# A change to a kernel

A Trainium2 kernel in Tile. Each change is traced through the code before it is run; then its result is given, and at the end why.

## The reference

~~~python
import numpy as np
import jax
import jax.numpy as jnp
def _softmax(x, axis=-1):
    return jax.nn.softmax(x, axis=axis)
def _gelu(x):
    return jax.nn.gelu(x, approximate=True)
def _silu(x):
    return jax.nn.silu(x)
def _sigmoid(x):
    return jax.nn.sigmoid(x)
def _layernorm(x, axis=-1, eps=1e-05):
    m = jnp.mean(x, axis=axis, keepdims=True)
    v = jnp.var(x, axis=axis, keepdims=True)
    return (x - m) / jnp.sqrt(v + eps)
def _scatter_add(tgt, idx, src, axis=0):
    return tgt.at[idx].add(src)
def _segment_sum(src, seg, n):
    return jax.ops.segment_sum(src, seg, n)
kernel_name = 'mk_gnn_preln_d1_gnn_r16_5f8bbf'
def setup_inputs(seed: int=0):
    np.random.seed(seed)
    _w = jnp.asarray
    def _rec_inputs():
        import jax
        import jax.numpy as jnp
        _gk = jax.random.key(seed)
        x = -0.0006008 + 1.001 * jax.random.normal(jax.random.fold_in(_gk, 1), (6250, 256), jnp.float32)
        src = jax.random.randint(jax.random.fold_in(_gk, 2), (100000,), 0, 6250, jnp.int32)
        dst = jnp.minimum((6250 * jax.random.uniform(jax.random.fold_in(_gk, 3), (100000,)) ** 2.0).astype(jnp.int32), 99999)
        _o = jnp.argsort(dst, stable=True)
        src = src[_o]
        dst = dst[_o]
        return (x, src, dst)
    x, src, dst = _rec_inputs()
    def _L0_gnn_setup():
        import jax, jax.numpy as jnp
        import numpy as np
        N_NODES = 625
        N_EDGES = 20000
        IN_F, HID_F, OUT_F = (256, 512, 256)
        def _glorot(key, shape):
            lim = np.sqrt(6.0 / (shape[0] + shape[1]))
            return jax.random.uniform(key, shape, jnp.float32, -lim, lim)
        def _sage_mean(h, src, dst, n, deg, W_self, W_neigh, b):
            msum = jax.ops.segment_sum(h[src], dst, num_segments=n)
            h_neigh = msum / jnp.clip(deg, 1.0)[:, None]
            return h @ W_self + h_neigh @ W_neigh + b
        def _sage_pool(h, src, dst, n, deg, W_pool, b_pool, W_self, W_neigh, b):
            hp = jax.nn.relu(h @ W_pool + b_pool)
            hmax = jax.ops.segment_max(hp[src], dst, num_segments=n)
            hmax = jnp.where(deg[:, None] > 0, hmax, 0.0)
            return h @ W_self + hmax @ W_neigh + b
        def _sage_gcn(h, src, dst, n, deg, W_neigh, b):
            msum = jax.ops.segment_sum(h[src], dst, num_segments=n)
            h_neigh = (msum + h) / (deg + 1.0)[:, None]
            return h_neigh @ W_neigh + b
        key = jax.random.key(seed)
        ks = jax.random.split(key, 16)
        inp = {'features': jax.random.normal(ks[0], (N_NODES, IN_F), jnp.float32), 'edge_src': jax.random.randint(ks[1], (N_EDGES,), 0, N_NODES, jnp.int32), 'edge_dst': jax.random.randint(ks[2], (N_EDGES,), 0, N_NODES, jnp.int32), 'W1_self': _glorot(ks[3], (IN_F, HID_F)), 'W1_neigh': _glorot(ks[4], (IN_F, HID_F)), 'b1': jnp.zeros((HID_F,), jnp.float32), 'W2_pool': _glorot(ks[5], (HID_F, HID_F)), 'b2_pool': jnp.zeros((HID_F,), jnp.float32), 'W2_self': _glorot(ks[6], (HID_F, HID_F)), 'W2_neigh': _glorot(ks[7], (HID_F, HID_F)), 'b2': jnp.zeros((HID_F,), jnp.float32), 'W3_neigh': _glorot(ks[8], (HID_F, HID_F)), 'b3': jnp.zeros((HID_F,), jnp.float32), 'W4_self': _glorot(ks[9], (HID_F, HID_F)), 'W4_neigh': _glorot(ks[10], (HID_F, HID_F)), 'b4': jnp.zeros((HID_F,), jnp.float32), 'W_fc': _glorot(ks[11], (HID_F, OUT_F)), 'b_fc': jnp.zeros((OUT_F,), jnp.float32)}
        return inp
    _L0_gnn_all = _L0_gnn_setup()
    _L0_gnn_in = {k: v for k, v in _L0_gnn_all.items() if k in ('W1_self', 'W1_neigh', 'b1', 'W2_pool', 'b2_pool', 'W2_self', 'W2_neigh', 'b2', 'W3_neigh', 'b3', 'W4_self', 'W4_neigh', 'b4', 'W_fc', 'b_fc')}
    del _L0_gnn_all
    return {'x': x, 'src': src, 'dst': dst, 'L0_gnn_W1_self': _L0_gnn_in['W1_self'], 'L0_gnn_W1_neigh': _L0_gnn_in['W1_neigh'], 'L0_gnn_b1': _L0_gnn_in['b1'], 'L0_gnn_W2_pool': _L0_gnn_in['W2_pool'], 'L0_gnn_b2_pool': _L0_gnn_in['b2_pool'], 'L0_gnn_W2_self': _L0_gnn_in['W2_self'], 'L0_gnn_W2_neigh': _L0_gnn_in['W2_neigh'], 'L0_gnn_b2': _L0_gnn_in['b2'], 'L0_gnn_W3_neigh': _L0_gnn_in['W3_neigh'], 'L0_gnn_b3': _L0_gnn_in['b3'], 'L0_gnn_W4_self': _L0_gnn_in['W4_self'], 'L0_gnn_W4_neigh': _L0_gnn_in['W4_neigh'], 'L0_gnn_b4': _L0_gnn_in['b4'], 'L0_gnn_W_fc': _L0_gnn_in['W_fc'], 'L0_gnn_b_fc': _L0_gnn_in['b_fc']}
def reference(x, src, dst, L0_gnn_W1_self, L0_gnn_W1_neigh, L0_gnn_b1, L0_gnn_W2_pool, L0_gnn_b2_pool, L0_gnn_W2_self, L0_gnn_W2_neigh, L0_gnn_b2, L0_gnn_W3_neigh, L0_gnn_b3, L0_gnn_W4_self, L0_gnn_W4_neigh, L0_gnn_b4, L0_gnn_W_fc, L0_gnn_b_fc):
    import jax
    import jax.numpy as jnp
    def _L0_gnn_ref(features, edge_src, edge_dst, W1_self, W1_neigh, b1, W2_pool, b2_pool, W2_self, W2_neigh, b2, W3_neigh, b3, W4_self, W4_neigh, b4, W_fc, b_fc):
        import jax, jax.numpy as jnp
        import numpy as np
        N_NODES = 625
        N_EDGES = 20000
        IN_F, HID_F, OUT_F = (256, 512, 256)
        def _glorot(key, shape):
            lim = np.sqrt(6.0 / (shape[0] + shape[1]))
            return jax.random.uniform(key, shape, jnp.float32, -lim, lim)
        def _sage_mean(h, src, dst, n, deg, W_self, W_neigh, b):
            msum = jax.ops.segment_sum(h[src], dst, num_segments=n)
            h_neigh = msum / jnp.clip(deg, 1.0)[:, None]
            return h @ W_self + h_neigh @ W_neigh + b
        def _sage_pool(h, src, dst, n, deg, W_pool, b_pool, W_self, W_neigh, b):
            hp = jax.nn.relu(h @ W_pool + b_pool)
            hmax = jax.ops.segment_max(hp[src], dst, num_segments=n)
            hmax = jnp.where(deg[:, None] > 0, hmax, 0.0)
            return h @ W_self + hmax @ W_neigh + b
        def _sage_gcn(h, src, dst, n, deg, W_neigh, b):
            msum = jax.ops.segment_sum(h[src], dst, num_segments=n)
            h_neigh = (msum + h) / (deg + 1.0)[:, None]
            return h_neigh @ W_neigh + b
        n = features.shape[0]
        deg = jax.ops.segment_sum(jnp.ones(edge_dst.shape[0], features.dtype), edge_dst, num_segments=n)
        h = _sage_mean(features, edge_src, edge_dst, n, deg, W1_self, W1_neigh, b1)
        h = _sage_pool(h, edge_src, edge_dst, n, deg, W2_pool, b2_pool, W2_self, W2_neigh, b2)
        h = _sage_gcn(h, edge_src, edge_dst, n, deg, W3_neigh, b3)
        h = _sage_mean(h, edge_src, edge_dst, n, deg, W4_self, W4_neigh, b4)
        return h @ W_fc + b_fc
    h = jnp.maximum(_layernorm(x, axis=-1), 0.0)
    x = x + _L0_gnn_ref(h, src, dst, L0_gnn_W1_self, L0_gnn_W1_neigh, L0_gnn_b1, L0_gnn_W2_pool, L0_gnn_b2_pool, L0_gnn_W2_self, L0_gnn_W2_neigh, L0_gnn_b2, L0_gnn_W3_neigh, L0_gnn_b3, L0_gnn_W4_self, L0_gnn_W4_neigh, L0_gnn_b4, L0_gnn_W_fc, L0_gnn_b_fc)
    return x
_drawn_inputs = setup_inputs
def setup_inputs(seed=0):
    import zlib
    import numpy as np
    out = dict(_drawn_inputs(seed))
    spreads = {'L0_gnn_b1': (0.0, 0.1),
     'L0_gnn_b2_pool': (0.0, 0.1),
     'L0_gnn_b2': (0.0, 0.1),
     'L0_gnn_b3': (0.0, 0.1),
     'L0_gnn_b4': (0.0, 0.1),
     'L0_gnn_b_fc': (0.0, 0.1)}
    factors = {}
    for name, (base, spread) in spreads.items():
        noise = np.random.default_rng([zlib.crc32(name.encode()), seed]).standard_normal(out[name].shape)
        drawn = base * np.exp(spread * noise) if base else spread * noise
        out[name] = jnp.asarray(drawn.astype(out[name].dtype))
    for name, factor in factors.items():
        out[name] = (out[name] * factor).astype(out[name].dtype)
    return out
~~~

## The kernel

This version passes the check below. Parts that the changes do not touch are left out, as marked.

~~~python
import math
from contextlib import ExitStack
import concourse.bass as bass
import concourse.tile as tile
from concourse import mybir
from concourse.masks import make_identity
from concourse._compat import with_exitstack
F32 = mybir.dt.float32
BF16 = mybir.dt.bfloat16
F16 = mybir.dt.float16
F8 = mybir.dt.float8e4
I32 = mybir.dt.int32
AF = mybir.ActivationFunctionType
ALU = mybir.AluOpType
AX = mybir.AxisListType
PSUM = bass.MemoryType.PSUM
DRAM = bass.MemoryType.DRAM
P = 128
EPS = 1e-5
PAD = 8191
G = 4
BLOCKS = (52, 100, 220, 180, 130, 100)
# ... lines 23 to 33 stand in the diff
def _edges_between(lo, hi, E, N):
    p = math.sqrt(min(hi, N) / N) - math.sqrt(lo / N)
    return E * p + Z_SIGMA * math.sqrt(E * p * (1.0 - p))
@with_exitstack
def kernel_body(ctx, tc, *aps):
    nc = tc.nc
    keep = ctx.enter_context(tc.tile_pool(name="keep", bufs=1))
    bad = keep.tile([P, 8 + MERGED], F32, name="bad")
    nc.vector.memset(bad, 0.0)
    fast_path(tc, bad, *aps)
    with tc.tile_pool(name="fl", bufs=1) as fp, tc.tile_pool(name="flp", bufs=1, space=PSUM) as pp:
        worst = fp.tile([P, 1], F32, name="worst")
        nc.vector.tensor_reduce(worst, bad, AX.X, ALU.max)
        ones = fp.tile([P, P], F32, name="ones_f")
        nc.vector.memset(ones, 1.0)
        pw = pp.tile([P, 1], F32, name="pw_f")
        nc.tensor.matmul(pw, ones, worst, start=True, stop=True)
        odd = fp.tile([P, 1], F32, name="odd")
        nc.vector.tensor_scalar(odd, pw, 1.0, None, op0=ALU.min)
        oddI = fp.tile([P, 1], I32, name="oddI")
        nc.vector.tensor_copy(oddI, odd)
        general = nc.values_load(oddI[:1, :1], min_val=0, max_val=1)
    with tc.If(general > 0):
        general_path(tc, *aps)
@with_exitstack
def fast_path(
    ctx, tc, bad, x, src, dst,
    W1_self, W1_neigh, b1, W2_pool, b2_pool, W2_self, W2_neigh, b2,
    W3_neigh, b3, W4_self, W4_neigh, b4, W_fc, b_fc, out,
):
    nc = tc.nc
    N, FI = x.shape
    E = src.shape[0]
    FH = W1_self.shape[1]
    FO = W_fc.shape[1]
    NT = (N + P - 1) // P
    NFULL = N // P
    NREM = N - NFULL * P
    NP = NT * P
    T = (E + P - 1) // P
    EP = T * P
    KI = FI // P
    KH = FH // P
    LG = 7
    assert NT % LG == 0 and FO == FI and 2 * FO == FH and E % 16 == 0 and sum(BLOCKS) == T
    JR = (T + P - 1) // P
    EX = JR * P * P
    NG = (T + G - 1) // G
    g_of = []
    for d in range(NT):
        m, s = _edges_below(d * P, E, N)
        m1, s1 = _edges_below((d + 1) * P, E, N)
        g0 = int(max(0.0, m - s) // (G * P)) if d else 0
        g1 = NG - 1 if d == NT - 1 else min(NG - 1, int((m1 + s1) // (G * P)))
        g_of.append((g0, g1))
    JC = g_of[HUB[0]][0] * G // P
    offs = [0]
    for tb in BLOCKS:
        offs.append(offs[-1] + tb * P)
    NB = len(BLOCKS)
    b_of = []
    for d in range(NT):
        m, s = _edges_below(d * P, E, N)
        m1, s1 = _edges_below((d + 1) * P, E, N)
        lo, hi = max(0.0, m - s) if d else 0.0, m1 + s1
        bl = [b for b in range(NB) if offs[b + 1] > lo and (offs[b] < hi or b == 0)]
        if d == NT - 1 and NB - 1 not in bl:
            bl.append(NB - 1)
        b_of.append((bl[0], bl[-1]))
    H1, H3, H4 = HUB
    WT = P // WIN
    NW = WT * H4
    assert H1 <= H3 <= H4 and NW + 1 <= 3 * P
    k_of = [math.ceil(_edges_between(w * WIN, (w + 1) * WIN, E, N) / P) for w in range(NW)]
    assert all(p >= q for p, q in zip(k_of, k_of[1:]))
    row_of, spans = {}, []
    nrow = 0
    for w0, w1_ in ((0, WT * H1), (WT * H1, NW)):
        for k in range(k_of[w0]):
            n = sum(1 for w in range(w0, w1_) if k_of[w] > k)
# ... lines 114 to 118 left out
    RB = nrow // P
# ... lines 120 to 127 left out
    tab_a = dram.tile([H4, P, NT, P // 2], BF16, name="tab_a")
# ... lines 129 to 136 left out
    with tc.tile_pool(name="pads", bufs=1) as pp:
# ... lines 138 to 174 left out
    at = 0
    for g0, g1 in g_of:
        m_at.append(at)
        at += g1 - g0 + 1
# ... lines 179 to 183 left out
    def bank(pool, tag, name, shape=None, bufs=None):
        t = pool.tile([P, FH], F32, tag=tag, name=name, **({"bufs": bufs} if bufs else {}))
        if shape is None:
            return t
        n = math.prod(shape)
# ... lines 189 to 234 left out
    def merged(*lists):
        keyed = [((i + 1.0) / len(l), n, i, f) for n, l in enumerate(lists)
                 for i, f in enumerate(l)]
        return [f for _, _, _, f in sorted(keyed, key=lambda v: v[:3])]
    def build(d, A, keys, pool, psb):
        sk, mk, r0 = keys
        work = []
        for w in range(d * WT, (d + 1) * WT):
            hold = {}
            for k in range(k_of[w]):
                r = row_of[w, k] - r0
                hots = {}
                def hot(r=r, hots=hots):
                    t = pool.tile([P, P], BF16, name="ht", bufs=3)
                    nc.scalar.activation(t, iota_b, AF.Abs, bias=sk[:, r : r + 1])
                    hots[0] = pool.tile([P, P], BF16, name="hs", bufs=LOOK + 3)
                    nc.scalar.activation(hots[0], t, AF.Relu, bias=one, scale=-1.0)
                    hots[1] = pool.tile([P, NT * WIN], BF16, name="hm", bufs=LOOK + 3)
                    nc.vector.tensor_scalar(hots[1], iota_w, mk[:, r : r + 1], None,
                                            op0=ALU.is_equal)
                def run(k=k, w=w, hots=hots, hold=hold):
                    if k == 0:
                        hold[0] = bank(psb, "pb", "pb", (NT * WIN,))
                    nc.tensor.matmul(hold[0], hots[0], hots[1], start=(k == 0),
                                     stop=(k == k_of[w] - 1))
                    if k == k_of[w] - 1:
                        c = (w % WT) * WIN
                        nc.scalar.copy(A[:, :, c : c + WIN],
                                       hold[0].rearrange("p (s c) -> p s c", c=WIN),
                                       saturate=True)
                        if w % WT == WT - 1:
                            nc.sync.dma_start(tab_a[d], A.bitcast(BF16))
                work.append((hot, run))
        return work
    LOOK = 4
    class Hub:
        def __init__(self, work=()):
            self.work, self.hot_at = [], []
            self.done = 0
            self.hot = 0
            self.passed = 0
            self.add(work)
        def add(self, work):
            for w in work:
                if isinstance(w, tuple):
                    self.hot_at.append(len(self.work))
                else:
                    w = (None, w)
                self.work.append(w)
        def left(self):
            return len(self.work) - self.done
        def advance(self, to):
            while self.done < min(to, len(self.work)):
                if self.work[self.done][0]:
                    self.passed += 1
                while self.hot < min(self.passed + LOOK, len(self.hot_at)):
                    self.work[self.hot_at[self.hot]][0]()
                    self.hot += 1
                self.work[self.done][1]()
                self.done += 1
    def sums(pool, psg, table, F, srcT, keyT, jb, h, done, deep, hub, wait=0, counts=0, todo=()):
# ... lines 296 to 313 left out
        for g in range(g_of[h][0], NG):
            pg = bank(psg, "pg", "pg", (F + counts,))
            n = min(G, T - g * G)
            for k in range(n):
# ... lines 318 to 329 left out
                at = j - j0 + 1
                if at > wait:
                    hub.advance(math.ceil(len(hub.work) * (at - wait) / (T - j0 - wait)))
                if todo and next(todo[0], None) is None:
                    todo.pop(0)
            for d in range(h, NT):
# ... lines 336 to 345 left out
                if g == g1:
                    todo.append(done(d, acc.pop(d)))
        while todo:
            for _ in todo.pop(0):
                pass
    def dense(ss, block, rows, F, psd, done, extra=0):
        hold = {}
        def run(s):
# ... lines 354 to 362 left out
            if s == ss[-1]:
                done(hold[0])
# ... lines 365 to 382 left out
    def segments():
# ... lines 384 to 393 left out
        for _ in range(8):
# ... lines 395 to 423 left out
    for d in range(H1, NT):
# ... lines 425 to 435 left out
    RB1 = -(-(max(row_of[w, k] for w in range(WT * H1) for k in range(k_of[w])) + 1) // P) * P
    sk1 = w1pool.tile([P, RB1], F32, name="sk1")
    mk1 = w1pool.tile([P, RB1], F32, name="mk1")
    with ExitStack() as pro:
# ... lines 440 to 537 left out
        has = ep.tile([1, NW], F32, name="hasw")
        nc.vector.tensor_sub(has, starts[:1, 1 : NW + 1], starts[:1, :NW])
        nc.vector.tensor_tensor(has, has, room, op=ALU.is_gt)
# ... lines 541 to 561 left out
        def window_rows(b):
            got = []
            for flat in (dflat, sflat):
# ... lines 565 to 569 left out
                got.append(t)
            f = ep.tile([P, 2, P], F32, name="wrowf", bufs=2)
            nc.vector.tensor_scalar(f[:, 0, :], got[0], atF[:, b, 1:2], None, op0=ALU.subtract)
            nc.vector.tensor_copy(f[:, 1, :], got[1])
# ... lines 574 to 606 left out
        def tail_keys():
# ... lines 608 to 628 left out
            for d in range(H1, NT):
# ... lines 630 to 648 left out
            lo = g_of[H1][0] * G - JC * P
# ... lines 650 to 664 left out
        for b in range(RB1 // P):
            window_rows(b)
        window_keys(0, RB1)
        nc.vector.tensor_copy(sk1, sk[:, :RB1])
        nc.vector.tensor_copy(mk1, mk[:, :RB1])
        for g in range(NT // LG):
# ... lines 671 to 674 left out
            if RB1 // P + g < RB:
                window_rows(RB1 // P + g)
        for _ in steps:
            pass
        tail_keys()
        window_keys(RB1, RB * P)
        nc.sync.dma_start(stash_k[:, 0, :], sk)
        nc.sync.dma_start(stash_k[:, 1, :], mk)
    with ExitStack() as on:
# ... lines 684 to 686 left out
        psb = on.enter_context(tc.tile_pool(name="psb1", bufs=2, space=PSUM))
        psd = on.enter_context(tc.tile_pool(name="psd1", bufs=2, space=PSUM))
        wk = on.enter_context(tc.tile_pool(name="fl1", bufs=2))
# ... lines 690 to 722 left out
        As = [wk.tile([P, NT, P], F8, name=f"A{i}", bufs=1) for i in range(2)]
        keys = (sk1, mk1, 0)
        todo = []
        builds = [build(d, As[d % 2], keys, wk, psb) for d in range(H1)]
        denses = [dense(range(NT), lambda s, A=As[d % 2]: A[:, s, :], h0_row, FI, psd,
                        lambda acc, d=d: todo.append(done1(d, acc)), extra=1)
                  for d in range(H1)]
        work = list(builds[0])
        first = len(work)
        for d in range(H1):
            work += merged(denses[d], builds[d + 1]) if d + 1 < H1 else denses[d]
        hub = Hub(work)
        hub.advance(first)
        todo.append(segments())
        sums(wk, psg, tab_h, FI, srcT, keyT, JC * P, H1, done1, 14, hub, counts=1, todo=todo)
    layer1.close()
    def node_rows(pool, psm):
# ... lines 740 to 756 left out
        d1, has = t(), t()
        nc.vector.tensor_scalar(d1, deg, 1.0, None, op0=ALU.add)
        nc.vector.reciprocal(rgcn, d1)
        nc.vector.tensor_scalar(has, deg, 0.0, None, op0=ALU.is_gt)
# ... lines 761 to 787 left out
        for k in range(4):
            over = t()[:1, :]
            nc.vector.memset(over, 0.0)
            if k % 2:
                nc.vector.tensor_tensor(over[:, H1 : NT - 1], lim[:, k, H1 : NT - 1],
                                        beg[:1, H1 + 1 :], op=ALU.is_lt)
            else:
                nc.vector.tensor_tensor(over[:, H1:], lim[:, k, H1:], beg[:1, H1:], op=ALU.is_gt)
            nc.vector.tensor_reduce(bad[:1, 4 + k : 5 + k], over, AX.X, ALU.max)
    span3 = ctx.enter_context(tc.tile_pool(name="span3", bufs=1))
    jb = g_of[H3][0] * G
# ... lines 799 to 802 left out
    acc3 = [span3.tile([P, FH], F32, name=f"acc3_{d}") for d in range(H3)]
# ... lines 804 to 810 left out
    with tc.tile_pool(name="fl2c", bufs=1) as ck, ExitStack() as late:
        pst = late.enter_context(tc.tile_pool(name="pst2", bufs=2, space=PSUM))
        psm = late.enter_context(tc.tile_pool(name="psm2", bufs=2, space=PSUM))
        psd = late.enter_context(tc.tile_pool(name="psd2", bufs=2, space=PSUM))
        psb = late.enter_context(tc.tile_pool(name="psb2", bufs=2, space=PSUM))
# ... lines 816 to 819 left out
        skR = ck.tile([P, RB * P - RB1], F32, name="skR")
        mkR = ck.tile([P, RB * P - RB1], F32, name="mkR")
        nc.scalar.dma_start(skR, stash_k[:, 0, RB1:])
        nc.scalar.dma_start(mkR, stash_k[:, 1, RB1:])
        keepT = ck.tile([P, NB, P], F32, name="keepTf")
        contT = ck.tile([P, NB, P], F32, name="contTf")
        xmore = late.enter_context(tc.tile_pool(name="xrows2", bufs=3))
# ... lines 827 to 836 left out
                                        op=ALU.is_equal)
                nc.vector.tensor_tensor(contT[:, b, 1:], rows[:, 0, 1:], rl[:, : P - 1],
                                        op=ALU.is_equal)
                for v in (keepT, contT):
                    nc.vector.memset(v[:, b, 0:1], 0.0)
                yield
        def products2(wp):
            wfc = load_w(wp, W_fc, KH, FO, "wfcf")
            b1c, b2c, b3c, b4c = (load_col(wp, b, f"col{i}")
                                  for i, b in enumerate((b1, b2, b3, b4)))
            bfc = load_row(wp, b_fc, FO, "bfcf")
            B4 = wp.tile([P, KH, FH], F32, name="B4f")
            V = wp.tile([P, KH, FH], F32, name="Vf")
            us = wp.tile([P, KH, FH], F32, name="usf")
            b4r = wp.tile([P, FO], F32, name="b4rf")
            b2r = wp.tile([P, FH], F32, name="b2rf")
            def prod(w, rhs, put):
                return product(wp, pst, psm, w, rhs, put)
            yield from prod(W4_self, wfc, B4[:, :, :FO])
            yield from prod(W4_neigh, wfc, B4[:, :, FO:])
            yield from prod(W3_neigh, B4, V)
            yield from prod(W2_neigh, V, un)
            yield from prod(W2_self, V, us)
            yield from prod(W1_self, us, usA)
            yield from prod(W1_neigh, us, usB)
            yield from bias_rows(psm, b1c, us, prow)
            yield from bias_rows(psm, b2c, V, b2r)
            nc.vector.tensor_add(prow, prow, b2r)
            yield from bias_rows(psm, b4c, wfc, b4r, bfc)
            yield from bias_rows(psm, b3c, B4, qrow)
            nc.vector.tensor_add(qrow[:, :FO], qrow[:, :FO], b4r)
        wk = late.enter_context(tc.tile_pool(name="fl2", bufs=2))
        top = late.enter_context(ExitStack())
        wpool = top.enter_context(tc.tile_pool(name="fw2", bufs=1))
        def carry(b, last):
            pt = bank(pst, "pt", "ptcf")
            for k in range(KH):
                nc.tensor.transpose(pt[:, k * P : (k + 1) * P], last[:, k * P : (k + 1) * P], ident)
            yield
            cT = wk.tile([P, KH, P], F32, name="cTf", bufs=1)
            for k in range(KH):
                seg = wk.tile([P, P + 1], F32, name="segf", bufs=2)
                nc.vector.memset(seg[:, 0:1], 0.0)
                nc.vector.tensor_tensor_scan(
                    seg[:, 1:], keepT[:, b, :], pt[:, k * P : (k + 1) * P], 0.0,
                    op0=ALU.mult, op1=ALU.max,
                )
                nc.vector.tensor_mul(cT[:, k, :], seg[:, :P], contT[:, b, :])
            yield
            pc = bank(psm, "pm", "pcf")
            for k in range(KH):
                nc.tensor.transpose(pc[:, k * P : (k + 1) * P], cT[:, k, :], ident)
            for _ in range(4):
                yield
            fix = wk.tile([P, FH], F32, name="fixf", bufs=1)
            nc.gpsimd.indirect_dma_start(
                out=fix, out_offset=None, in_=runs[b],
                in_offset=bass.IndirectOffsetOnAxis(ap=fixI[:, b : b + 1], axis=0),
            )
            for _ in range(4):
                yield
            nc.vector.tensor_tensor(fix, fix, pc, op=ALU.max)
            nc.gpsimd.indirect_dma_start(
                out=runs[b],
                out_offset=bass.IndirectOffsetOnAxis(ap=fixI[:, b : b + 1], axis=0),
                in_=fix, in_offset=None,
            )
            for _ in range(4):
                yield
        def totals(d):
            tots = []
            for b in range(b_of[d][0], b_of[d][1] + 1):
                t = wk.tile([P, FH], F32, name="tot", bufs=4)
                nc.gpsimd.indirect_dma_start(
                    out=t, out_offset=None, in_=runs[b],
                    in_offset=bass.IndirectOffsetOnAxis(ap=rows_of[b][:, d : d + 1], axis=0),
                )
                tots.append(t)
            th = wk.tile([P, 2 * KI, P], F32, name="th2", bufs=2)
            nc.scalar.dma_start(th, tab_t[d].rearrange("p (k n) -> p k n", n=P))
# ... lines 917 to 923 stand in the diff
                nc.vector.tensor_tensor(hm, hm, t, op=ALU.max)
            yield
            pt = bank(pst, "pt", "pt_hTf", (KH, P))
            for j in range(KH):
                nc.tensor.transpose(pt[:, j, :], hm[:, j * P : (j + 1) * P], ident)
            hT = wk.tile([P, KH, P], F32, name="hTf")
            nc.scalar.copy(hT, pt)
            pm = bank(psm, "pm", "pm_prf")
            for k in range(KI):
                nc.tensor.matmul(pm, th[:, k, :], usA[:, k, :], start=(k == 0), stop=False)
            yield
            for k in range(KI):
                nc.tensor.matmul(pm, th[:, KI + k, :], usB[:, k, :], start=False, stop=False)
            yield
            for c in range(KH):
                nc.tensor.matmul(pm, hT[:, c, :], un[:, c, :], start=False, stop=(c == KH - 1))
                if c == 1:
                    yield
            pr = wk.tile([P, FH], F32, name="prf")
            nc.vector.tensor_add(pr, pm, prow)
# ... lines 944 to 950 stand in the diff
                ready.append((d, r3))
# ... lines 952 to 958 stand in the diff
        def early_products():
            batch = dict(ready)
            ss = sorted(batch)
            ready.clear()
# ... lines 963 to 969 stand in the diff
                             lambda s: batch[s], FH, psd, lambda v, d=d: add3(d, v))
                early.add([(load, work[0])] + work[1:])
# ... lines 972 to 982 stand in the diff
        at = 0
        for b in reversed(range(NB)):
            tb = BLOCKS[b]
            t0 = offs[b] // P
            prev = None
            for s0 in range(0, tb, G2):
                n = min(G2, tb - s0)
                X = (xmore if at // G2 % 2 else xpool).tile([P, G2, FH], F32, name="X2")
                for k in range(n):
                    t = t0 + s0 + k
                    nc.gpsimd.indirect_dma_start(
                        out=X[:, k, :], out_offset=None, in_=tab_p,
                        in_offset=bass.IndirectOffsetOnAxis(ap=srcI[:, t : t + 1], axis=0),
                    )
                    if s0 + k:
                        nc.vector.scalar_tensor_tensor(
                            X[:, k, :], prev, same[:, t : t + 1], X[:, k, :],
                            op0=ALU.mult, op1=ALU.max,
                        )
                    prev = X[:, k, :]
                    at += 1
                    if at > 8:
                        next(steps, None)
                        if todo and next(todo[0], 0) == 0:
                            todo.pop(0)
                    if at == MADE_AT:
                        for _ in steps:
                            pass
# ... lines 1011 to 1022 stand in the diff
                    if tiles and not ends and begun2 < NT * (at - FIRST_AT) / (T - 20 - FIRST_AT):
                        now.append(done2(tiles.pop(0)))
                        begun2 += 1
                    for g in list(now):
                        if next(g, 0) == 0:
                            now.remove(g)
                r0 = s0
                if b < MERGED:
                    r0 = s0 // 2
                    if s0 + n < tb:
                        t = t0 + s0 + 1
                        nc.vector.scalar_tensor_tensor(
                            X[:, 0, :], prev, same[:, t : t + 1], X[:, 0, :],
                            op0=ALU.mult, op1=ALU.max,
                        )
                        n = 1
                nc.sync.dma_start(
                    runs[b][r0 * P : (r0 + n) * P, :].rearrange("(g p) f -> p g f", p=P),
                    X[:, :n, :],
                )
            end = carry(b, prev)
            next(end)
            ends.append(end)
            last_b = b
        for _ in end:
            pass
        tiles += [d for d in reversed(range(NT)) if b_of[d][0] == 0]
        while tiles or now:
            if tiles and len(now) < 2:
                now.append(done2(tiles.pop(0)))
            for g in list(now):
                if next(g, 0) == 0:
                    now.remove(g)
        early.advance(len(early.work))
    def stream(pool, chunks, check):
        got = {}
        where = {(d, s): i for i, (d, s0, s1) in enumerate(chunks) for s in range(s0, s1)}
        def load(i):
            if i >= len(chunks):
                return
            d, s0, s1 = chunks[i]
            got[i] = pool.tile([P, 7, P], F8, name="ac", bufs=5)
            t = got[i][:, : s1 - s0, :]
            nc.scalar.dma_start(t.bitcast(BF16), tab_a[d, :, s0:s1, :])
            if check:
                m = pool.tile([P, 1], F32, name="am")
                many = pool.tile([P, 7, P], BF16, name="many", bufs=1)
                nc.vector.tensor_scalar(many[:, : s1 - s0, :], t, 16.0, 0.0, op0=ALU.is_ge,
                                        op1=ALU.add, accum_out=m)
                nc.vector.tensor_tensor(bad[:, 3:4], bad[:, 3:4], m, op=ALU.max)
        for i in range(4):
            load(i)
        def block(d, s):
            i = where[d, s]
            if s == chunks[i][1]:
                load(i + 4)
            return got[i][:, s - chunks[i][1], :]
        return block
    def resident(pool, table, F, s0, s1):
        zt = pool.tile([P, s1 - s0, 3 * F], BF16, name=f"zt{s0}", bufs=1)
        nc.sync.dma_start(zt, table[s0 * P : s1 * P, :].rearrange("(c p) f -> p c f", p=P))
        return {s: zt[:, s - s0, :] for s in range(s0, s1)}
    with ExitStack() as on:
        psd = on.enter_context(tc.tile_pool(name="psd3", bufs=2, space=PSUM))
        psg = on.enter_context(tc.tile_pool(name="psg3", bufs=3, space=PSUM))
        psm = on.enter_context(tc.tile_pool(name="psm3", bufs=2, space=PSUM))
        zk = on.enter_context(tc.tile_pool(name="fz4", bufs=1))
        Z4 = {}
        z4_early = ((16, 23), (23, 30), (30, 37))
        z4_late = ((0, 7), (7, 14), (14, 16), (37, 44), (44, NT))
        with tc.tile_pool(name="fl3", bufs=2) as wk:
            def done3(d, acc):
                q = wk.tile([P, FH], F32, name="q", bufs=2)
                if d < H3:
                    nc.vector.tensor_add(q, acc, acc3[d])
                    nc.vector.scalar_tensor_tensor(q, q, rgcn[:, d : d + 1], qrow,
                                                   op0=ALU.mult, op1=ALU.add)
                else:
                    if d in Z3:
                        z = Z3[d]
                    else:
                        z = wk.tile([P, 3 * FH], BF16, name="zown", bufs=2)
                        nc.sync.dma_start(z, tab_r[d * P : (d + 1) * P, :])
                        yield 1
                        yield 1
                        yield 1
                    own = bank(psm, "pm", "pm_own")
                    for part in range(3):
                        nc.tensor.matmul(own, ident_b, z[:, part * FH : (part + 1) * FH],
                                         start=(part == 0), stop=(part == 2))
                    yield 1
                    nc.vector.tensor_add(acc, acc, own)
                    nc.vector.scalar_tensor_tensor(q, acc, rgcn[:, d : d + 1], qrow,
                                                   op0=ALU.mult, op1=ALU.add)
                n = P if d < NFULL else NREM
                xr = wk.tile([P, FI], F32, name="xrf")
                nc.scalar.dma_start(xr[:n, :], x[d * P : d * P + n, :])
                q3 = wk.tile([P, 3 * FO], BF16, name="q3")
                parts(q[:, FO:], FO, q3)
                nc.sync.dma_start(tab_s[d * P : (d + 1) * P, :], q3)
                yield 1
                nc.vector.tensor_add(xr[:n, :], xr[:n, :], q[:n, :FO])
                nc.sync.dma_start(xq[d * P : d * P + n, :], xr[:n, :])
                yield 1
# ... lines 1127 to 1133 stand in the diff
            block = stream(wk, [(d, s0, s1) for d in range(H3) for s0, s1 in late], False)
            todo = []
            work = []
            for d in range(H3):
                work += dense([s for s0, s1 in late for s in range(s0, s1)], lambda s, d=d: block(d, s), lambda s: Z3[s], FH, psd,
                              lambda acc, d=d: todo.append(done3(d, acc)))
            sums(wk, psg, tab_r, FH, srcE, keyE, jb, H3, done3, 7, Hub(work), wait=14, todo=todo)
        with tc.tile_pool(name="fl4", bufs=2) as wk:
            def done4(d, acc):
                n = P if d < NFULL else NREM
                xr = wk.tile([P, FI], F32, name="xr4", bufs=3)
                nc.scalar.dma_start(xr[:n, :], xq[d * P : d * P + n, :])
                yield 1
                nc.vector.scalar_tensor_tensor(xr[:n, :], acc[:n, :], rmean[:n, d : d + 1],
                                               xr[:n, :], op0=ALU.mult, op1=ALU.add)
                nc.sync.dma_start(out[d * P : d * P + n, :], xr[:n, :])
            for s0, s1 in z4_late:
                Z4.update(resident(wk, tab_s, FO, s0, s1))
            order = [*z4_early, *z4_late]
            block = stream(wk, [(d, s0, s1) for d in range(H4) for s0, s1 in order], True)
            todo = []
            work = []
            for d in range(H4):
                work += dense([s for s0, s1 in order for s in range(s0, s1)],
                              lambda s, d=d: block(d, s), lambda s: Z4[s], FO, psd,
                              lambda acc, d=d: todo.append(done4(d, acc)))
            sums(wk, psg, tab_s, FO, srcE, keyE, jb, H4, done4, 14, Hub(work), wait=4, todo=todo)
@with_exitstack
def general_path(
    ctx: ExitStack,
    tc: tile.TileContext,
    x: bass.AP,
    src: bass.AP,
    dst: bass.AP,
    W1_self: bass.AP,
    W1_neigh: bass.AP,
    b1: bass.AP,
    W2_pool: bass.AP,
    b2_pool: bass.AP,
    W2_self: bass.AP,
    W2_neigh: bass.AP,
    b2: bass.AP,
    W3_neigh: bass.AP,
    b3: bass.AP,
    W4_self: bass.AP,
    W4_neigh: bass.AP,
    b4: bass.AP,
    W_fc: bass.AP,
    b_fc: bass.AP,
    out: bass.AP,
):
    nc = tc.nc
    N, FI = x.shape
    E = src.shape[0]
    FH = W1_self.shape[1]
    FO = W_fc.shape[1]
    NT = (N + P - 1) // P
    NFULL = N // P
    NREM = N - NFULL * P
    T = (E + P - 1) // P
    EP = T * P
    ELAST = E - (P - 1) * T
    PAD_DST = (NT + 1) * P
    ZROW = EP
    KI = FI // P
    KH = FH // P
    LG = 7
    assert NT % LG == 0 and FO == FI and 2 * FO == FH and 0 < ELAST <= T
    KEY_BITS = PAD_DST.bit_length()
    const = ctx.enter_context(tc.tile_pool(name="const", bufs=1))
    dram = ctx.enter_context(tc.tile_pool(name="dram", bufs=1, space=DRAM))
    pst = ctx.enter_context(tc.tile_pool(name="pst", bufs=2, space=PSUM))
    psm = ctx.enter_context(tc.tile_pool(name="psm", bufs=4, space=PSUM))
    psh = ctx.enter_context(tc.tile_pool(name="psh", bufs=1, space=PSUM))
    res = ctx.enter_context(tc.tile_pool(name="res", bufs=1))
    tab_h0 = dram.tile([N, FI], F32, name="tab_h0")
    tab_hp = dram.tile([N, FH], F32, name="tab_hp")
    tab_pr = dram.tile([N, FH], F32, name="tab_pr")
    tab_q = dram.tile([N, FO], F32, name="tab_q")
    run_i = dram.tile([EP + 1, FI], F32, name="run_i")
# ... lines 1214 to 1226 left out
    before = const.tile([P, P], F32, name="before")
    nc.vector.tensor_scalar(before, diff, 0.0, None, op0=ALU.is_gt)
# ... lines 1229 to 1241 left out
    with tc.tile_pool(name="edges", bufs=1) as ep:
# ... lines 1243 to 1247 left out
        def load_edges(tl, v, first, last_n):
            nc.sync.dma_start(
                tl[: P - 1, :],
                v[first : first + (P - 1) * T].rearrange("(p t) -> p t", t=T),
            )
            a = first + (P - 1) * T
# ... lines 1254 to 1272 left out
        with tc.tile_pool(name="sort", bufs=1) as sp:
# ... lines 1274 to 1340 left out
    with tc.tile_pool(name="cm", bufs=1) as cp:
# ... lines 1342 to 1386 left out
    with tc.tile_pool(name="ln", bufs=3) as lp:
# ... lines 1388 to 1448 left out
    def carry(last, run, F, op):
        with tc.tile_pool(name="carry", bufs=1) as cp:
# ... lines 1451 to 1482 left out
    def total(pool, run, i, F, bufs=6):
# ... lines 1484 to 1499 left out
    def self_part():
        with tc.tile_pool(name="self", bufs=2) as sp:
# ... lines 1502 to 1520 left out
    def weight_products():
        with tc.tile_pool(name="wt", bufs=1) as wp:
# ... lines 1523 to 1583 left out
    def node_rows():
        with tc.tile_pool(name="nr", bufs=1) as np_:
# ... lines 1586 to 1611 left out
            has = np_.tile([P, NT], F32, name="has")
# ... lines 1613 to 1629 left out
    with tc.tile_pool(name="l1", bufs=2) as wk:
# ... lines 1631 to 1655 left out
    with tc.tile_pool(name="x2", bufs=6) as xp:
        aggregate(xp, tab_hp, run_h, FH, 2, ALU.max)
    with tc.tile_pool(name="l2", bufs=2) as wk:
# ... lines 1659 to 1667 left out
    with tc.tile_pool(name="x3", bufs=6) as xp:
        aggregate(xp, tab_pr, run_h, FH, 2, ALU.add)
    with tc.tile_pool(name="l3", bufs=3) as wk:
# ... lines 1671 to 1681 left out
    with tc.tile_pool(name="x4", bufs=6) as xp:
        aggregate(xp, tab_q, run_i, FO, 4, ALU.add)
    with tc.tile_pool(name="l4", bufs=3) as wk:
# ... lines 1685 to 1717 left out
~~~

## The check

Each version is built for the chip and then run in the instruction-level simulator with its race detector on. The run must end, and the outputs must be finite and agree with the reference within bounds. A version can fail by a data race, a semaphore race, a deadlock, NaN or inf, wrong values, a read of memory that it has not written, or a refusal by the build. The simulator fills memory that was never written with NaN and refuses most reads of bytes that still belong to an earlier tile. Tile gives a tile its slot at its first write; tiles of one tag take their slots in the order in which the code first writes them, while other ready work may be reordered; a deadlock over slots is found when the kernel is built.

## Change 1, to the kernel above

~~~diff
--- before.py
+++ after.py
@@ -23,11 +23,12 @@
 MERGED = 3
 Z_SIGMA = 5.0
 WIN = 8
-HUB = (8, 16, 18)
-EARLY = (6, 38)
+HUB = (8, 18, 18)
+EARLY = (13, 49)
 MADE_AT = 64
 FIRST_AT = 112
-EARLY_AT = 250
+MADE_BY = 256
+EARLY_AT = 236
 def _edges_below(n, E, N):
     f = math.sqrt(min(n, N) / N)
     return E * f, Z_SIGMA * math.sqrt(E * f * (1.0 - f))
@@ -917,7 +918,7 @@
             return tots, th
         def done2(d):
             tots, th = totals(d)
-            for _ in range(4):
+            for _ in range(8):
                 yield
             hm = tots[0]
             for t in tots[1:]:
@@ -944,7 +945,7 @@
             yield
             if d < H3:
                 add3(d, pr)
-            r3 = early_pool[0].tile([P, 3 * FH], BF16, name="r3", bufs=2 * BATCH + 1)
+            r3 = early_pool[0].tile([P, 3 * FH], BF16, name="r3", bufs=2 * BATCH)
             parts(pr, FH, r3)
             nc.sync.dma_start(tab_r[d * P : (d + 1) * P, :], r3)
             if EARLY[0] <= d < EARLY[1]:
@@ -952,7 +953,7 @@
                 if len(ready) == BATCH or d == EARLY[0]:
                     early_products()
             yield
-        BATCH = 4
+        BATCH = 8
         ready = []
         early = Hub()
         early_pool = []
@@ -963,7 +964,7 @@
             for d in range(H3):
                 got = {}
                 def load(d=d, got=got):
-                    got[0] = early_pool[0].tile([P, BATCH, P], F8, name="ae", bufs=LOOK + 3)
+                    got[0] = early_pool[0].tile([P, BATCH, P], F8, name="ae", bufs=LOOK + 2)
                     nc.sync.dma_start(got[0][:, : len(ss), :].bitcast(BF16),
                                       tab_a[d, :, ss[0] : ss[-1] + 1, :])
                 work = dense(ss, lambda s, got=got: got[0][:, s - ss[0], :],
@@ -972,11 +973,7 @@
         todo = [chains(), node_rows(wk, psm)]
         steps = products2(wpool)
         A = wk.tile([P, NT, P], F8, name="A", bufs=1)
-        first, rest = (
-            [w for d in ds for w in build(d, A, (skR, mkR, RB1), wk, psb)]
-            for ds in (range(H1, H3), range(H3, H4))
-        )
-        hub = Hub(first + rest)
+        hub = Hub([w for d in range(H1, H4) for w in build(d, A, (skR, mkR, RB1), wk, psb)])
         tiles, begun2 = [], 0
         ends = []
         now = []
@@ -1011,12 +1008,9 @@
                         top.close()
                         early_pool.append(
                             top.enter_context(tc.tile_pool(name="early3", bufs=1)))
-                    if at <= EARLY_AT:
-                        hub.advance(math.ceil(len(first) * max(0, at - 16) / (EARLY_AT - 16)))
-                    else:
-                        hub.advance(len(first) + math.ceil(
-                            len(rest) * (at - EARLY_AT) / (T - 100 - EARLY_AT)))
-                    early.advance(early.done + math.ceil(early.left() / 40))
+                    hub.advance(math.ceil(len(hub.work) * max(0, at - 16) / (MADE_BY - 16)))
+                    if at > EARLY_AT:
+                        early.advance(early.done + math.ceil(early.left() / 30))
                     if s0 + k > 2 and ends and next(ends[0], 0) == 0:
                         ends.pop(0)
                         tiles += [d for d in reversed(range(NT)) if b_of[d][0] == last_b]
@@ -1127,7 +1121,7 @@
                 for s0, s1 in z4_early:
                     if d == s1 - 1:
                         Z4.update(resident(zk, tab_s, FO, s0, s1))
-            late = ((EARLY[1], 44), (44, NT), (0, EARLY[0]))
+            late = ((0, 7), (7, EARLY[0]))
             Z3 = {}
             for s0, s1 in late:
                 Z3.update(resident(wk, tab_r, FH, s0, s1))
~~~

### Trace

1. The hunks in order.
- Constants: `HUB` (8,16,18) to (8,18,18), `EARLY` (6,38) to (13,49), `EARLY_AT` 250 to 236, new `MADE_BY = 256`.
- `done2` yields 8 times instead of 4 after its gathers.
- Tag `r3` goes from 2*4+1 = 9 slots to 2*8 = 16, and `BATCH` from 4 to 8.
- Tag `ae` goes from LOOK+3 = 7 slots of 512 B to LOOK+2 = 6 slots of 1024 B.
- `first`/`rest` become one Hub over `range(H1, H4)`.
- The advance of `hub` is linear up to `MADE_BY`; `early` advances only past `EARLY_AT`, by left/30.
- `late` in layer 3 becomes `((0, 7), (7, EARLY[0]))`.
- Through `H3`, the change also touches `acc3`, `jb`, `done3`, and the layer 3 calls to `stream` and `sums`.

2. Sizes. N = 6250 gives NT = 49; E = 100000 gives T = 782, and the blocks sum to 52+100+220+180+130+100 = 782. `assert H1 <= H3 <= H4` holds as 8, 18, 18. NW = 16*18 = 288, so NW+1 = 289 is within 384. `H1` and `H4` are unchanged, so the row layout, RB, RB1 and `tab_a`'s first dimension stay.

3. Does the `ae` tag still have enough slots? `advance` raises `passed` for the current item and then issues loads up to `passed + LOOK`. That leaves the current tile plus four ahead, five live, against six slots. The seventh load waits only for matmuls already written in the code.

4. Can an early load read `tab_a[d]` before its build writes it? `hub` holds d = 8..17 and finishes at at = 256. A batch gives 18*8 = 144 early items. The first advance comes at at = 237 with ceil(144/30) = 5. By at = 245 about 38 items are emitted, so d is near 4 and loads reach about d = 9. `hub` is then at 229/240, well past d = 9. By at = 256 early is near d = 8 or 9, with loads near 13, and every build has been emitted. Each `tab_a[d]` row is written ahead of its load.

5. Does `r3` with 16 slots hold the batches? `begun2` permits 49 tiles over 650 steps, about 13 steps a tile, or 106 steps a batch. Draining 144 items at left/30 takes about 47 steps to reach 30, then about 30 single steps, near 77 in all. One batch drains while the next fills. The range 13..48 has 36 tiles: four full batches and a remainder of four, released by `d == EARLY[0]`. Bursts at block ends are modest, so no slot wait is evident here.

6. Space. `r3` grows from 27 KiB to 48 KiB and `ae` by 2.5 KiB, while `acc3` gains two 2 KiB tiles. These come with the release of `fw2` through `top.close()`, but the definitions of `xpool` and several persistent tiles are left out, so no total can be formed. In layer 3 resident `Z3` falls from 17 to 13 tiles, 3 KiB each, which frees 12 KiB.

7. Do early and late cover all source tiles of layer 3? Early takes 13..48 and late 0..12, with chunks of 7 and 6 in `[P, 7, P]`. The lambda `lambda s: Z3[s]` finds 0..12. In `done3` a tile d >= 18 is no longer in `Z3`, so it takes the `zown` load from `tab_r`, which layer 2 wrote. That access is covered.

8. Next question: who writes `tab_s` before the early residents read it? `z4_early = ((16, 23), (23, 30), (30, 37))` is unchanged. In `done3` the line `if d == s1 - 1:` runs `Z4.update(resident(zk, tab_s, FO, s0, s1))`. For d = 22 this reads rows 16*128 to 23*128-1. The writer is `nc.sync.dma_start(tab_s[d * P : (d + 1) * P, :], q3)` in each tile's own `done3`.

9. With H3 = 16, tiles 16..22 were all finished by `sums`, ascending, before 22's load. With H3 = 18, `for d in range(h, NT)` starts at 18. Tiles 16 and 17 finish only through `dense`, whose work is appended `for d in range(H3)`, making them the last two of 18.

10. Put numbers to the order. For d = 18 the mean edge is 100000*sqrt(2304/6250) = 60716, minus 5*154 = 59944, so the first group is 117 and j0 = 468. Tile 22 ends near 68632+734 = 69366, group 135. There `at` is about 19*4 = 76, and the hub has done (76-14)/(782-468-14) = 62/300, about 21 percent: tile 3 or 4 of 18. The queue of `todo` delays 22's generator by a handful of steps. Tile 16 completes near 17/18 of the hub, about at = 297, and 17 at the end.

11. Can Tile repair that order? It derives dependencies from access history in program order, so a read emitted before a write gets no wait on that later write; the write waits for the read instead. Hence no race, but `Z4[16]` and `Z4[17]` hold whatever `tab_s` held in rows 2048..2303. No printed line writes them earlier. The DRAM declaration and the `pads` block are left out; the name suggests padding only, but this is not shown.

12. Follow the bytes. `z4_late` covers 0..15 and 37..48, so 16 and 17 are never reloaded. Every layer 4 `dense` for d in 0..17 uses `lambda s: Z4[s]` over all 49 tiles. Unwritten DRAM is filled with NaN.

13. Weighing. The `tab_s` ordering fault is fixed by the emitted order and occurs on every schedule. A build refusal over space is possible but cannot be totalled. The forecast is NaN from the unwritten rows; reporting it as a never-written read is the nearest alternative, and wrong finite values would need a hidden zero fill.

Verdict before the run: it produces NaN or inf (chance of passing: 4 in 100).

### Result

The version produced NaN or inf.

~~~text
NonfiniteError: tab_s_69 has 196608 nan elements, 28.57142857142857%
~~~

## Trying a fix

Steps 8 to 12 found this fault. The 196608 NaN elements of `tab_s_69` are tiles 16 and 17, 2*128*768, and 28.57 percent is two of the seven tiles in `(16, 23)`. The early range must start at `H3` = 18, and `z4_late` must take both tiles.

~~~diff
--- before.py
+++ after.py
@@ -1083,6 +1083,6 @@
         zk = on.enter_context(tc.tile_pool(name="fz4", bufs=1))
         Z4 = {}
-        z4_early = ((16, 23), (23, 30), (30, 37))
-        z4_late = ((0, 7), (7, 14), (14, 16), (37, 44), (44, NT))
+        z4_early = ((18, 23), (23, 30), (30, 37))
+        z4_late = ((0, 7), (7, 14), (14, 18), (37, 44), (44, NT))
         with tc.tile_pool(name="fl3", bufs=2) as wk:
             def done3(d, acc):
~~~

Tiles 18 to 22 write `tab_s` in ascending order before the early load, and tiles 16 and 17 are loaded after layer 3. The ranges still cover all 49 tiles, none longer than seven. `zk` loses 3 KiB per partition and `fl4` gains 3 KiB, so layer 4's total stays and layer 3's falls. The run had already built, so space is a small risk; a later fault that the NaN stopped from showing is the main one. Chance of passing: 90 in 100.

The patched version passed the check.

The run confirms that the patched version builds and passes; it was not run on a chip. The patch cures the fault: every early range now starts at or above `H3`, and all 49 tiles are still loaded once. It keeps the whole change and gives up only the early load of tiles 16 and 17, which `z4_late` now loads after layer 3.

## Why change 1 failed

The rule is in the code: each tile's rows of `tab_s` are written only by its own `done3`, and a load traced before a write cannot wait for that write. So every tile of a range loaded at `if d == s1 - 1:` must have its `tab_s` write traced before that load. Tiles that `sums` finishes in ascending order meet this; a tile from `dense` meets it only if its `done3` has already run that far. With `HUB[1]` = 16, the start of `(16, 23)` protected these lines.

A chip would be harmed too (not run): the load comes before the writes in the program, so `Z4[16]` and `Z4[17]` would carry old DRAM bytes into layer 4.

The trace in hindsight. The verdict before the first run was right. Steps 8 to 10 decided it, by asking who writes tiles 16 and 17 before tile 22's resident; their numbers (group 117, group 135, 62/300, at about 297) recount correctly.

Step 4 is false in "about 38 items": with its own 144 items, the nine advances from at = 237 to 245 emit 41, in d = 5. Loads still reach 9, so its conclusion stands.

Step 5 is false in "about 47 steps to reach 30" and "near 77 in all": the recount gives 37 and 67, which only adds slack.

Step 11 left open whether unseen lines fill `tab_s`; the NaN count settles that they do not fill these two tiles. Step 6's space doubt is settled as well, since the version built and ran. The pass of the patched version shows that no second fault was hidden behind the NaN in this check.

To carry over. When a constant moves tiles from one producer loop to another, recheck every load triggered by a single tile's completion and covering a range: each tile in the range must still be written earlier in the code than that trigger.
